# Sign test of the refined eigenvectors: coupling flag in place of a fixed threshold

A Trainium2 kernel in raw Bass, reviewed for correctness before it was run.

## The reference

~~~python
import numpy as np
import jax
import jax.numpy as jnp
def _softmax(x, axis=-1):
    return jax.nn.softmax(x, axis=axis)
def _gelu(x):
    return jax.nn.gelu(x, approximate=True)
def _silu(x):
    return jax.nn.silu(x)
def _sigmoid(x):
    return jax.nn.sigmoid(x)
def _layernorm(x, axis=-1, eps=1e-05):
    m = jnp.mean(x, axis=axis, keepdims=True)
    v = jnp.var(x, axis=axis, keepdims=True)
    return (x - m) / jnp.sqrt(v + eps)
def _scatter_add(tgt, idx, src, axis=0):
    return tgt.at[idx].add(src)
def _segment_sum(src, seg, n):
    return jax.ops.segment_sum(src, seg, n)
kernel_name = 'mk_adj_preln_d2_adj_r2_aa3cb6'
def setup_inputs(seed: int=0):
    np.random.seed(seed)
    _w = jnp.asarray
    def _rec_inputs():
        import jax
        import jax.numpy as jnp
        _gk = jax.random.key(seed)
        x = -0.0003929 + 0.9999 * jax.random.normal(jax.random.fold_in(_gk, 1), (128, 128, 128), jnp.float32)
        _w = (1.0 + jnp.arange(128, dtype=jnp.float32)) ** (-0.5)
        _w = _w / _w.mean()
        _pij = jnp.clip(0.125 * _w[:, None] * _w[None, :], 0.0, 1.0)
        _a = jax.random.uniform(jax.random.fold_in(_gk, 2), (128, 128)) < _pij
        _a = jnp.logical_or(_a, jnp.swapaxes(_a, -1, -2))
        _a = jnp.logical_or(_a, jnp.eye(128, dtype=bool))
        _af = _a.astype(jnp.float32)
        _d = jnp.maximum(_af.sum(-1), 1.0) ** (-0.5)
        _af = _af * _d[..., :, None] * _d[..., None, :]
        adj = _af
        return (x, adj)
    x, adj = _rec_inputs()
    def _L0_gnn_setup():
        import jax, jax.numpy as jnp
        import numpy as np
        B, N, D_IN, HID, D_OUT = (64, 512, 128, 128, 128)
        key = jax.random.key(seed)
        kf, ka, kw1, kw2 = jax.random.split(key, 4)
        features = jax.random.normal(kf, (B, N, D_IN), dtype=jnp.float32)
        A = jax.random.uniform(ka, (N, N), dtype=jnp.float32)
        A = 0.5 * (A + A.T)
        lim1 = float(np.sqrt(6.0 / (D_IN + HID)))
        lim2 = float(np.sqrt(6.0 / (HID + D_OUT)))
        W1 = jax.random.uniform(kw1, (D_IN, HID), minval=-lim1, maxval=lim1, dtype=jnp.float32)
        b1 = jnp.zeros((HID,), jnp.float32)
        W2 = jax.random.uniform(kw2, (HID, D_OUT), minval=-lim2, maxval=lim2, dtype=jnp.float32)
        b2 = jnp.zeros((D_OUT,), jnp.float32)
        return {'features': features, 'A': A, 'W1': W1, 'b1': b1, 'W2': W2, 'b2': b2}
    _L0_gnn_all = _L0_gnn_setup()
    _L0_gnn_in = {k: v for k, v in _L0_gnn_all.items() if k in ('W1', 'b1', 'W2', 'b2')}
    del _L0_gnn_all
    def _L1_gnn_setup():
        import jax, jax.numpy as jnp
        import numpy as np
        B, T, D, H = (64, 1024, 128, 128)
        MAX_SKIP = 4
        def _lstm_last(Wih, Whh, bih, bhh, xs):
            N, _, Hd = xs.shape
            bias = bih + bhh
            def step(carry, x_t):
                h, c = carry
                g = x_t @ Wih.T + h @ Whh.T + bias
                i, f, gg, o = jnp.split(g, 4, axis=-1)
                c = jax.nn.sigmoid(f) * c + jax.nn.sigmoid(i) * jnp.tanh(gg)
                h = jax.nn.sigmoid(o) * jnp.tanh(c)
                return ((h, c), None)
            init = (jnp.zeros((N, Hd), xs.dtype), jnp.zeros((N, Hd), xs.dtype))
            (h_last, _), _ = jax.lax.scan(step, init, jnp.swapaxes(xs, 0, 1))
            return h_last
        key = jax.random.key(seed)
        ks = jax.random.split(key, 8)
        s = 0.05
        x = jax.random.normal(ks[0], (B, T, D), jnp.float32)
        adj = jax.random.uniform(ks[1], (T, T), jnp.float32) / T
        Wg0 = jax.random.normal(ks[2], (D, H), jnp.float32) * s
        bg0 = jnp.zeros((H,), jnp.float32)
        Wg1 = jax.random.normal(ks[3], (H, H), jnp.float32) * s
        bg1 = jnp.zeros((H,), jnp.float32)
        Wih = jax.random.normal(ks[4], (MAX_SKIP, 4 * H, H), jnp.float32) * s
        Whh = jax.random.normal(ks[5], (MAX_SKIP, 4 * H, H), jnp.float32) * s
        bih = jax.random.normal(ks[6], (MAX_SKIP, 4 * H), jnp.float32) * s
        bhh = jax.random.normal(ks[7], (MAX_SKIP, 4 * H), jnp.float32) * s
        return dict(x=x, adj=adj, Wg0=Wg0, bg0=bg0, Wg1=Wg1, bg1=bg1, Wih=Wih, Whh=Whh, bih=bih, bhh=bhh)
    _L1_gnn_all = _L1_gnn_setup()
    _L1_gnn_in = {k: v for k, v in _L1_gnn_all.items() if k in ('Wg0', 'bg0', 'Wg1', 'bg1', 'Wih', 'Whh', 'bih', 'bhh')}
    del _L1_gnn_all
    return {'x': x, 'adj': adj, 'L0_gnn_W1': _L0_gnn_in['W1'], 'L0_gnn_b1': _L0_gnn_in['b1'], 'L0_gnn_W2': _L0_gnn_in['W2'], 'L0_gnn_b2': _L0_gnn_in['b2'], 'L1_gnn_Wg0': _L1_gnn_in['Wg0'], 'L1_gnn_bg0': _L1_gnn_in['bg0'], 'L1_gnn_Wg1': _L1_gnn_in['Wg1'], 'L1_gnn_bg1': _L1_gnn_in['bg1'], 'L1_gnn_Wih': _L1_gnn_in['Wih'], 'L1_gnn_Whh': _L1_gnn_in['Whh'], 'L1_gnn_bih': _L1_gnn_in['bih'], 'L1_gnn_bhh': _L1_gnn_in['bhh']}
def reference(x, adj, L0_gnn_W1, L0_gnn_b1, L0_gnn_W2, L0_gnn_b2, L1_gnn_Wg0, L1_gnn_bg0, L1_gnn_Wg1, L1_gnn_bg1, L1_gnn_Wih, L1_gnn_Whh, L1_gnn_bih, L1_gnn_bhh):
    import jax
    import jax.numpy as jnp
    def _L0_gnn_ref(features, A, W1, b1, W2, b2):
        import jax, jax.numpy as jnp
        import numpy as np
        B, N, D_IN, HID, D_OUT = (64, 512, 128, 128, 128)
        deg = jnp.sum(A, axis=0) + jnp.sum(A, axis=1) - jnp.diagonal(A)
        d_inv_sqrt = jnp.where(deg > 0, jax.lax.rsqrt(deg), 0.0)
        L = jnp.diag(deg) - A
        L_norm = d_inv_sqrt[:, None] * L * d_inv_sqrt[None, :]
        _, U = jnp.linalg.eigh(L_norm)
        agg = jnp.einsum('mn,bnd->bmd', U.T, features)
        h = jax.nn.relu(agg @ W1 + b1)
        out = h @ W2 + b2
        return jnp.einsum('nm,bmd->bnd', U, out)
    def _L1_gnn_ref(x, adj, Wg0, bg0, Wg1, bg1, Wih, Whh, bih, bhh):
        import jax, jax.numpy as jnp
        import numpy as np
        B, T, D, H = (64, 1024, 128, 128)
        MAX_SKIP = 4
        def _lstm_last(Wih, Whh, bih, bhh, xs):
            N, _, Hd = xs.shape
            bias = bih + bhh
            def step(carry, x_t):
                h, c = carry
                g = x_t @ Wih.T + h @ Whh.T + bias
                i, f, gg, o = jnp.split(g, 4, axis=-1)
                c = jax.nn.sigmoid(f) * c + jax.nn.sigmoid(i) * jnp.tanh(gg)
                h = jax.nn.sigmoid(o) * jnp.tanh(c)
                return ((h, c), None)
            init = (jnp.zeros((N, Hd), xs.dtype), jnp.zeros((N, Hd), xs.dtype))
            (h_last, _), _ = jax.lax.scan(step, init, jnp.swapaxes(xs, 0, 1))
            return h_last
        h = jax.nn.relu(jnp.einsum('ts,bsh->bth', adj, x @ Wg0 + bg0))
        h = jax.nn.relu(jnp.einsum('ts,bsh->bth', adj, h @ Wg1 + bg1))
        Bv, Tv, Hd = h.shape
        for p in range(1, MAX_SKIP + 1):
            nw = Tv // p
            wins = h[:, :nw * p, :].reshape(Bv * nw, p, Hd)
            last = _lstm_last(Wih[p - 1], Whh[p - 1], bih[p - 1], bhh[p - 1], wins)
            idx = jnp.arange(nw) * p + (p - 1)
            h = h.at[:, idx, :].set(last.reshape(Bv, nw, Hd))
        return h
    h = jnp.maximum(_layernorm(x, axis=-1), 0.0)
    x = x + _L0_gnn_ref(h, adj, L0_gnn_W1, L0_gnn_b1, L0_gnn_W2, L0_gnn_b2)
    h = jnp.maximum(_layernorm(x, axis=-1), 0.0)
    x = x + _L1_gnn_ref(h, adj, L1_gnn_Wg0, L1_gnn_bg0, L1_gnn_Wg1, L1_gnn_bg1, L1_gnn_Wih, L1_gnn_Whh, L1_gnn_bih, L1_gnn_bhh)
    return x
_drawn_inputs = setup_inputs
def setup_inputs(seed=0):
    import zlib
    import numpy as np
    out = dict(_drawn_inputs(seed))
    spreads = {'L0_gnn_b1': (0.0, 0.1),
     'L0_gnn_b2': (0.0, 0.1),
     'L1_gnn_bg0': (0.0, 0.8),
     'L1_gnn_bg1': (0.0, 0.8)}
    factors = {'L1_gnn_Wg0': 8.0,
     'L1_gnn_Wg1': 8.0,
     'L1_gnn_Wih': 8.0,
     'L1_gnn_Whh': 8.0,
     'L1_gnn_bih': 3.175,
     'L1_gnn_bhh': 3.223}
    for name, (base, spread) in spreads.items():
        noise = np.random.default_rng([zlib.crc32(name.encode()), seed]).standard_normal(out[name].shape)
        drawn = base * np.exp(spread * noise) if base else spread * noise
        out[name] = jnp.asarray(drawn.astype(out[name].dtype))
    for name, factor in factors.items():
        out[name] = (out[name] * factor).astype(out[name].dtype)
    return out
~~~

## The kernel before

This version passed the check below.

Parts that the change does not touch are left out, as marked.

~~~python
from contextlib import ExitStack
import concourse.bass as bass
from concourse import mybir
F32 = mybir.dt.float32
ALU = mybir.AluOpType
ACT = mybir.ActivationFunctionType
AX_X = mybir.AxisListType.X
N = 128
F = 16
LEAF = 16
LEVELS = 4
SPLITS = [[64], [32, 96], [16, 48, 80, 112]]
LANES = 2 * LEVELS
QR_SWEEPS = 16
DEFLATE = 8.0 * 2.0 ** -24
QR_EPS2 = (2.0 ** -24) ** 2
TINY = 1e-30
QR_PER = 88
CONTRARY = 2e-5
REGULAR = 1e-12
REFINES = 3
BATCH, D = 128, 128
GB = 4
STREAMS = 4
ROUNDS = BATCH // (GB * STREAMS)
GW = GB * D
SKIPS = 4
LN_EPS = 1e-5
GATE_I, GATE_F, GATE_G, GATE_O = range(4)
TWIST = N // 2
HALF = GW // 2
GROUPS = BATCH // GB
RING = 8
FIRST = ROUNDS // 2 * STREAMS * GB
CELLS = [(1, 0, 0, N // 2), (1, 0, N // 2, N // 2)] + [(p, j, 0, N // p) for p in range(2, SKIPS + 1) for j in range(p)]
class Tally:
    def __init__(self, sem, base=0):
        self.sem, self.base, self.n = sem, base, 0
    def did(self, ins):
        ins.then_inc(self.sem, 1)
        self.n += 1
        return self.n
    def last(self, eng):
        eng.wait_ge(self.sem, self.base + self.n)
def build(nc, t_in, out):
    with ExitStack() as ctx:
        def sb(name, shape, dt=F32):
            return ctx.enter_context(nc.sbuf_tensor(name, shape, dt))
        def sem(name):
            return ctx.enter_context(nc.semaphore(name))
        banks = [ctx.enter_context(nc.psum_tensor(f"bank{i}", [128, 512], F32)) for i in range(8)]
        adj = sb("adj", [N, N])
        ident = sb("ident", [N, N + 1])
        ones = sb("ones", [N, N])
        below = sb("below", [N, N + 1])
        iota_f = sb("iota_f", [N, N])
        iota_p = sb("iota_p", [N, 1])
        grid = sb("grid", [N, F])
        Lap = sb("Lap", [N, N])
        A = sb("A", [N, N])
        uB = sb("uB", [N, 2, N])
        UC = sb("UC", [N, N, 3])
        Um = UC[:, :, 2]
        wB = sb("wB", [N, N])
        sc = sb("sc", [N, 64])
# ... lines 66 to 70 left out
        PV = sb("PV", [N, 8 * GW])
        RC = sb("RC", [N, N * LANES])
        BIG = sb("BIG", [N, 8 * GW])
# ... lines 74 to 76 left out
        U = sb("U", [N, N])
        UT = sb("UT", [N, N])
        QT = sb("QT", [N, N])
        cnt = sb("cnt", [N, F])
        XG = sb("XG", [N, F])
# ... lines 82 to 84 left out
        EV = sb("EV", [N, LEVELS, N])
# ... lines 86 to 88 left out
        X = sb("X", [N, BATCH, D])
# ... lines 90 to 93 left out
        bias_nat = sb("bias_nat", [4 * SKIPS, 2, D])
        ahead = sb("ahead", [N, STREAMS * GW])
        act_scratch = sb("act_scratch", [N, 1])
        bias = sb("bias", [N, 4 * SKIPS])
# ... lines 98 to 100 left out
        G0 = sb("G0", [N, N])
        spare = sb("spare", [N, 16 * GW])
        w_nat = spare[:, 0:2 * SKIPS * 4 * D].rearrange("n (c p g h) -> n c p g h", c=2, p=SKIPS, g=4)
        X_CHUNKS = 4
# ... lines 105 to 126 left out
        PARTS = sum(2 for _, j, _, _ in CELLS if j)
        MIX, LIN, ZED, CONV, CELL = range(5)
        TURN = CELL + len(CELLS)
        ORDER = [(LIN, i) for i in range(STREAMS)]             + [(n, i) for slot in range(ZED, TURN + 1) for pair, n in (((0, 1), slot), ((2, 3), slot - 1))
               for i in pair if n > LIN] + [(TURN + 1, i) for i in range(STREAMS)] + [(TURN, i) for i in (2, 3)]
        NORM_AT = [c for c, (_, j, _, _) in enumerate(CELLS) if j][:GB]
# ... lines 133 to 153 left out
        rs_out = sem("rs_out")
        st1, st2, tw = sem("st1"), sem("st2"), sem("tw")
        pool_s = sem("pool_s")
        pool_q = sem("pool_q")
        stv = sem("stv")
        q_in = sem("q_in")
        q_pe = sem("q_pe")
        q_act = sem("q_act")
        stored = sem("stored")
        block = ctx.enter_context(nc.Block())
        STEPS = N - 1
        ST, DEN, SGE1, SGE, K3, NHP, PT, R, ACOL = range(10, 19)
        MU = 8
        HUM, HU, HV, HG = range(20, 24)
        def two_sigma(k):
            return sc[:, 24 + k % 2:25 + k % 2]
        def sign(k):
            return sc[:, 26 + k % 2:27 + k % 2]
        def half_x(k):
            return sc[:, 28 + k % 2:29 + k % 2]
        def live(k):
            return slice(k + 1, N)
        def S_(i):
            return sc[:, i:i + 1]
        d16, e16 = leaf[:, 0:16], leaf[:, 16:32]
        am = leaf[:, 32:48]
        tmp = leaf[:, 48:64]
        oh = leaf[:, 64:80]
        runs = [leaf2[:, 0:32], leaf2[:, 32:64]]
        pick = leaf2[:, 64:112].rearrange("p (c f) -> p c f", f=LEAF)
        sg = leaf[:, 96:160]
        rho, y16, we, we2, lift, ey, c16, gam, ne16, neg16 = (leaf3[:, c * LEAF:(c + 1) * LEAF] for c in range(10))
        SIG, T0, R_ = (pick[:, c, 0:1] for c in range(3))
        pieces = [BIG[:, c * GW:(c + 1) * GW] for c in range(8)] + [PV[:, c * GW:(c + 1) * GW] for c in range(8)] \
            + [spare[:, c * GW:(c + 1) * GW] for c in range(16)]
        gI, gF, gG, gO, cS, HS, tS, hS = ([pieces[STREAMS * c + i] for i in range(STREAMS)] for c in range(8))
        hs = [ahead[:, i * GW:(i + 1) * GW] for i in range(STREAMS)]
        gate_out = {GATE_I: gI, GATE_G: gG, GATE_F: gF, GATE_O: gO}
        mixS, linS, yS, zS = gF, gG, gO, cS
        z0S = gO
        hT = [BIG[:, (6 + c) * GW:(7 + c) * GW] for c in range(2)]
        ring = [spare[:, (8 + c) * GW:(9 + c) * GW] for c in range(RING)]
        Q1, QH, QA, QU, QI, QV = (ahead[:, c * N:(c + 1) * N] for c in range(6))
        QP = [ahead[:, (6 + c) * N:(7 + c) * N] for c in range(2)]
        QL = [ahead[:, (8 + c) * N:(9 + c) * N] for c in range(2)]
        DOUBLINGS = 6
        diag2 = BIG[:, 5 * GW:5 * GW + 2 * N]
        def squares_done(e):
            return 5 if e == 1 else 2 * e + 2
        def sum_done(e):
            return 2 * e + 5 if e < DOUBLINGS else 2 * DOUBLINGS + 4
        def powers_kept(e):
            return 6 if e == 1 else 3 * e + (2 if e < DOUBLINGS else 1)
        def sum_kept(e):
            return 2 if e == 0 else 3 * e + (6 if e < DOUBLINGS - 1 else 5 if e < DOUBLINGS else 3)
        def batches(v):
            return v.rearrange("p (b t) -> p b t", b=GB)
        def nodes(v):
            return v.rearrange("p (n b) -> p n b", b=GB)
        def window(v, p, j, w0, nw):
            first = w0 * p + j
            return nodes(v)[:, first:first + (nw - 1) * p + 1:p, :]
        bank = [[banks[2 * i + c % 2][:] for c in range(4)] for i in range(STREAMS)]
        def gate(i, q, T):
            return banks[2 * i + (q in (GATE_F, GATE_O))][:, HALF * (q in (GATE_G, GATE_O)):][:, 0:T]
        x_dram = t_in["x"].rearrange("b n d -> n b d")
        out_dram = out.rearrange("b n d -> n b d")
        STAT_LAG = 2
        def stat_at(k):
            return max(0, k - STAT_LAG) + sum(k > 10 * (e + 1) for e in range(BATCH - STEPS + STAT_LAG))
        @block.sync
        def _(sp):
            sp.dma_start(adj[:], t_in["adj"]).then_inc(adj_in, 16)
            for c in range(X_CHUNKS):
                r = slice(c * BATCH // X_CHUNKS, (c + 1) * BATCH // X_CHUNKS)
                sp.dma_start(X[:, r, :], x_dram[:, r, :]).then_inc(x_in[c], 16)
            for c, name in enumerate(("L1_gnn_Wih", "L1_gnn_Whh")):
                for p in range(SKIPS):
                    sp.dma_start(w_nat[:, c, p], t_in[name][p].rearrange("(g u) h -> u g h", g=4)).then_inc(weights_in, 16)
            for t, name in ((W1, "L0_gnn_W1"), (W2, "L0_gnn_W2"), (Wg0, "L1_gnn_Wg0"), (Wg1, "L1_gnn_Wg1")):
                sp.dma_start(t[:], t_in[name]).then_inc(weights_in, 16)
            for t, name in ((b2B, "L0_gnn_b2"), (bg0B, "L1_gnn_bg0"), (bg1B, "L1_gnn_bg1")):
                sp.dma_start(t[:], t_in[name].rearrange("(a d) -> a d", a=1).to_broadcast([N, D])).then_inc(weights_in, 16)
            sp.dma_start(b1[:], t_in["L0_gnn_b1"].rearrange("(d a) -> d a", a=1)).then_inc(weights_in, 16)
            for c, name in enumerate(("L1_gnn_bih", "L1_gnn_bhh")):
                sp.dma_start(bias_nat[:, c, :], t_in[name].rearrange("p (g u) -> (p g) u", g=4)).then_inc(weights_in, 16)
            for g in range(GROUPS):
                if g >= RING:
                    sp.wait_ge(x1_ready[g % STREAMS], (g - RING) // STREAMS + 1)
                sp.dma_start(batches(ring[g % RING]), x_dram[:, g * GB:(g + 1) * GB, :]).then_inc(ring_in[g % RING], 16)
            with nc.sync.Fori(0, ROUNDS) as it:
                for i in range(STREAMS):
                    b = bass.ds(it * (STREAMS * GB) + i * GB, GB)
# ... lines 247 to 250 left out
        def _(pool):
            p = Tally(consts)
            nc.gpsimd.memset(ones[:], 1.0).then_inc(pool_s, 1)
            pool.wait_ge(pool_s, 1)
            p.did(nc.gpsimd.affine_select(out=ident[:, 0:N], in_=ones[:], compare_op=ALU.is_equal, fill=0.0,
                                          base=0, pattern=[[-1, N]], channel_multiplier=1))
            p.did(nc.gpsimd.affine_select(out=below[:, 0:N], in_=ones[:], compare_op=ALU.is_gt, fill=0.0,
                                          base=0, pattern=[[-1, N]], channel_multiplier=1))
            p.did(nc.gpsimd.iota(iota_f[:], pattern=[[1, N]], base=0, channel_multiplier=0,
# ... lines 260 to 268 left out
            S = lambda i, n=1: sg[:, i:i + n]
# ... lines 270 to 278 left out
            TT = nc.gpsimd.tensor_tensor
            TS = nc.gpsimd.tensor_scalar
            with nc.gpsimd.Fori(0, QR_SWEEPS) as k:
# ... lines 282 to 290 left out
                op(TT(y16[:, 0:15], lift[:, 0:15], y16[:, 0:15], ALU.subtract))
                n_live = go(TS(tmp[:, 0:15], y16[:, 0:15], 0.0, None, ALU.is_gt))
                go(TS(runs[0][:, 0:14], y16[:, 1:15], 0.0, None, ALU.is_le))
                pool.wait_ge(pool_q, n_live)
# ... lines 295 to 358 left out
        def _(act):
# ... lines 360 to 462 left out
            def gates(it, c, i, qs):
                p, j, _, nw = CELLS[c]
                T = GB * nw
# ... lines 466 to 473 left out
            def cell_tanh(it, c, i):
                T = GB * CELLS[c][3]
# ... lines 476 to 508 left out
        B = [b[:, 0:N] for b in banks]
        M = [x[:] for x in m]
        @block.tensor
        def _(pe):
            n = [0]
            def mms(*jobs):
                n[0] += 1
                pe.wait_ge(to_pe, n[0])
# ... lines 517 to 522 left out
            def householder(k):
# ... lines 524 to 534 left out
                nc.tensor.matmul(banks[2][:, 0:1], A[:], u_c, start=True, stop=True).then_inc(p_ready, 1)
            mms((B[3], ones[:], M[0]))
            mms((B[3], M[6]))
            for k in range(LEAF):
                householder(k)
            mms((B[3], ones[:], M[2]))
            for k in range(LEAF, STEPS):
                householder(k)
            mms((B[3], ones[:], M[2]), (B[4], Um, Um))
            pe.wait_ge(q_in, 1)
            nc.tensor.transpose(B[3], Q1, ident[:, 0:N]).then_inc(q_pe, 1)
# ... lines 546 to 575 left out
            K = 4 * SKIPS
            nc.tensor.matmul(banks[0][:, N:N + K], bias_nat[:, 0, :], ident[0:K, 0:K], start=True, stop=False)
            nc.tensor.matmul(banks[0][:, N:N + K], bias_nat[:, 1, :], ident[0:K, 0:K],
                             start=False, stop=True).then_inc(small_turned, 1)
            pe.wait_ge(w_kept, 2 * SKIPS + 2)
            nc.tensor.matmul(banks[1][:, 0:N], bg0B[:], adjT[:], start=True, stop=True).then_inc(small_turned, 1)
            for c in range(2):
                pe.wait_ge(stv, c + 1)
                ins = nc.tensor.matmul(banks[6][:, 0:1], BIG[:, c * N:(c + 1) * N], ones[:, 0:1],
                                       start=(c == 0), stop=(c == 1))
            ins.then_inc(from_pe, 1)
            def turn(g):
                pe.wait_ge(normed, g + 1)
                if g >= 2:
                    pe.wait_ge(h_kept, g - 1)
                for b in range(GB):
                    last = nc.tensor.transpose(banks[g % 2][:, b * D:(b + 1) * D], hs[g % STREAMS][:, b * D:(b + 1) * D],
                                               ident[:, 0:N])
                last.then_inc(turned_h, 1)
            def first_product(g):
                pe.wait_ge(h_kept, g + 1)
                if g >= 2:
                    pe.wait_ge(first_kept, g - 1)
                for b in range(GB):
                    last = nc.tensor.matmul(banks[4 + g % 2][:, b * D:(b + 1) * D], hT[g % 2][:, b * D:(b + 1) * D], W1[:],
                                            start=True, stop=True)
                last.then_inc(first_ready, 1)
            for g in range(GROUPS + 1):
                if g < GROUPS:
                    turn(g)
                if g:
                    first_product(g - 1)
            pe.wait_ge(first_kept, GROUPS)
            def also(*jobs):
                for j in jobs:
                    last = nc.tensor.matmul(j[0], j[1], j[2], start=True, stop=True)
                last.then_inc(from_pe, 1)
            mms((banks[6][:, 0:1], sc[:, 30:31].to_broadcast([N, N]), ones[:, 0:1]))
            mms((B[3], V4[:, 0, :]))
            pe.wait_ge(q_act, sum_kept(DOUBLINGS) + 2)
            mms((B[4], QT[:], M[1]))
            also((B[7], M[1], QT[:]), (banks[2][:, 0:1], QT[:], sc[:, 31:32]))
            for r in range(REFINES):
                mms((B[3], Lap[:], U[:]))
                also((B[5], U[:], U[:]))
                mms((B[6], ones[:], V4[:, 1, :]))
                mms((B[4], U[:], M[0]))
                mms((B[1], ones[:], M[2]))
                if r == REFINES - 1:
                    mms((banks[0][:, 0:2 * N], ones[:], diag2))
                mms((B[3], UT[:], M[5]))
                also((B[2], M[5], UT[:]))
            mms((B[6], sc[:, 32:33].to_broadcast([N, N]), U[:]))
            also((banks[5][:, 0:1], U[:], sc[:, 32:33]))
            pe.wait_ge(eig_done, 1)
            for it in range(ROUNDS):
                for i in range(STREAMS):
                    g = it * STREAMS + i
                    for b in range(GB):
                        last = nc.tensor.matmul(bank[i][3 * it % 2][:, b * N:(b + 1) * N], X[:, g * GB + b, :], U[:],
                                                start=True, stop=True)
                    last.then_inc(hid_ready[i], 1)
                for i in range(STREAMS):
                    pe.wait_ge(relu_ready[i], it + 1)
                    if it:
                        pe.wait_ge(x1_ready[i], it)
                    for b in range(GB):
                        last = nc.tensor.matmul(bank[i][(3 * it + 1) % 2][:, b * D:(b + 1) * D],
                                                linS[i][:, b * N:(b + 1) * N], W2[:], start=True, stop=True)
                    last.then_inc(out_ready[i], 1)
                if it == 0:
                    pe.wait_ge(eig_done, 2)
                for i in range(STREAMS):
                    pe.wait_ge(out_kept[i], it + 1)
                    nc.tensor.matmul(bank[i][(3 * it + 2) % 2], UT[:], z0S[i], start=True, stop=True).then_inc(back_ready[i], 1)
            def mix(it, i, later):
                pe.wait_ge(h1_ready[i], it + 1)
                if later:
                    pe.wait_ge(acts_ready[i], it * len(CELLS))
                for b in range(GB):
                    last = nc.tensor.matmul(bank[i][0][:, b * N:(b + 1) * N], hs[i][:, b * D:(b + 1) * D], adjT[:],
                                            start=True, stop=True)
                last.then_inc(mix_ready[i], 1)
            def turn_back(it, i):
                pe.wait_ge(hidden_ready[i], it * len(CELLS) + len(CELLS))
                for b in range(GB):
                    last = nc.tensor.transpose(bank[i][1][:, b * D:(b + 1) * D], nodes(HS[i])[:, :, b],
                                               ident[:, 0:N])
                last.then_inc(turned_ready[i], 1)
            def lin(it, i):
                pe.wait_ge(mix_kept[i], it + 1)
                nc.tensor.matmul(bank[i][2], Wg0[:], mixS[i], start=True, stop=True).then_inc(lin_ready[i], 1)
            def zed(it, i):
                pe.wait_ge(y_ready[i], it + 1)
                for b in range(GB):
                    last = nc.tensor.matmul(bank[i][3][:, b * D:(b + 1) * D], yS[i][:, b * N:(b + 1) * N], Wg1[:],
# ... lines 672 to 679 left out
            def cell(it, c, i):
                p, j, w0, nw = CELLS[c]
                T = GB * nw
# ... lines 683 to 728 left out
        def _(dve):
            t = Tally(v_)
            V = nc.vector
# ... lines 732 to 745 left out
            I = ident[:, 0:N]
# ... lines 747 to 757 left out
            op(V.tensor_copy(M[1], B[3]))
            op(V.tensor_scalar(M[3], M[1], 0.0, None, ALU.is_gt))
            V.tensor_scalar(M[4], M[1], TINY, None, ALU.max).then_inc(rs_in, 1)
            dve.wait_ge(rs_in, 1)
# ... lines 762 to 782 left out
            def householder(k, before):
# ... lines 784 to 823 left out
                dve.wait_ge(p_ready, k + 1)
                n_r = step(V.scalar_tensor_tensor(out=S(R), in0=banks[2][:, 0:1], scalar=S(HV), in1=S(PT),
                                                  op0=ALU.mult, op1=ALU.add))
                n_nhp = step(V.scalar_tensor_tensor(out=S(NHP), in0=banks[2][:, 0:1], scalar=-1.0, in1=h_k,
                                                    op0=ALU.mult, op1=ALU.mult))
                dve.wait_ge(hv, n_r)
                V.scalar_tensor_tensor(out=x_c, in0=S(HG), scalar=S(K3), in1=S(R),
                                       op0=ALU.mult, op1=ALU.subtract).then_inc(x_ready, 1)
# ... lines 832 to 866 left out
            def go(ins):
                return t.did(ins)
            def tell(ins):
                ins.then_inc(to_pe, 1)
                asked[0] += 1
# ... lines 872 to 878 left out
            def told():
                dve.wait_ge(to_pe, asked[0])
            rows = tell(V.tensor_tensor(M[2], A[:], I, ALU.mult))
            op(V.scalar_tensor_tensor(out=QH, in0=hB[:], scalar=-1.0, in1=below[:, 0:N], op0=ALU.mult, op1=ALU.mult))
            hear(rows)
# ... lines 884 to 991 left out
            sturm(st1)
            below_j = [BIG[:, c * N:(c + 1) * N] for c in range(2)]
            n_b = [go(V.tensor_scalar(below_j[c], iota_f[:], cnt[:, c:c + 1], None, ALU.is_ge)) for c in range(2)]
            for f in range(2, F):
# ... lines 996 to 1019 left out
            GAM, ONE, DOWN, UP, ZD, ZU = (BIG[:, c * GW:(c + 1) * GW].rearrange("p (l n) -> p l n", l=LEVELS)
                                          for c in range(6))
            TWO = [slice(0, 2), slice(2, 4)]
            LEAST, NORM, INV = 56, 20, 24
            def twisted(sem):
# ... lines 1025 to 1044 left out
                s.last(dve)
                n_r = go(V.reciprocal(RC[:, (N - 1) * LANES:], PV[:, (N - 1) * LANES:N * LANES]))
                n_g, n_a, n_d, n_u, n_o, n_zd, n_zu, n_v = ([0] * LEVELS for _ in range(8))
                for l in range(LEVELS):
                    n_g[l] = go(V.scalar_tensor_tensor(out=GAM[:, l, :], in0=back[0][:, l, :], scalar=lam4[:, l:l + 1],
                                                       in1=fore[0][:, l, :], op0=ALU.add, op1=ALU.add))
                dve.wait_ge(v_, n_r)
                n_r = go(V.tensor_scalar(RC[:], RC[:], 1e15, -1e15, ALU.min, ALU.max))
                go(V.memset(DOWN[:, :, 0:1], 0.0))
                for h in TWO:
                    dve.wait_ge(v_, n_g[h.stop - 1])
                    n_g[h.start] = go(V.tensor_tensor(GAM[:, h, :], GAM[:, h, :], D4[:, h, :], ALU.subtract))
                for h in TWO:
                    dve.wait_ge(v_, n_g[h.start])
                    n_a[h.start] = go(V.scalar_tensor_tensor(out=ONE[:, h, :], in0=GAM[:, h, :], scalar=-1.0,
                                                             in1=GAM[:, h, :], op0=ALU.mult, op1=ALU.max))
                dve.wait_ge(v_, n_r)
                for h in TWO:
                    n_d[h.start] = go(V.tensor_tensor(DOWN[:, h, 1:N], EV[:, h, 0:N - 1], back[1][:, h, 1:N], ALU.mult))
                for h in TWO:
                    dve.wait_ge(v_, n_a[h.start])
                    n_a[h.start] = go(V.tensor_reduce(S(LEAST + h.start, 2), ONE[:, h, :], AX_X, ALU.min))
                for h in TWO:
                    n_u[h.start] = go(V.tensor_tensor(UP[:, h, :], EV[:, h, :], fore[1][:, h, :], ALU.mult))
                for l in range(LEVELS):
                    dve.wait_ge(v_, n_a[l // 2 * 2])
                    n_o[l] = go(V.tensor_scalar(ONE[:, l, :], ONE[:, l, :], S(LEAST + l), None, ALU.is_le))
                for l in range(LEVELS):
                    dve.wait_ge(v_, max(n_o[l], n_u[l // 2 * 2]))
                    n_zd[l] = go(V.tensor_tensor_scan(ZD[:, l, :], DOWN[:, l, :], ONE[:, l, :], 0.0, ALU.mult, ALU.add))
                    n_zu[l] = go(V.tensor_tensor_scan(ZU[:, l, ::-1], UP[:, l, ::-1], ONE[:, l, ::-1], 0.0,
                                                      ALU.mult, ALU.add))
                for h in TWO:
                    dve.wait_ge(v_, n_zu[h.stop - 1])
                    n_zd[h.start] = go(V.tensor_tensor(ZD[:, h, :], ZD[:, h, :], ZU[:, h, :], ALU.add))
                for h in TWO:
                    dve.wait_ge(v_, n_zd[h.start])
                    n_v[h.start] = go(V.tensor_tensor(V4[:, h, :], ZD[:, h, :], ONE[:, h, :], ALU.subtract))
                for l in range(LEVELS):
                    dve.wait_ge(v_, n_v[l // 2 * 2])
                    go(V.tensor_tensor_reduce(out=ZD[:, l, :], in0=V4[:, l, :], in1=V4[:, l, :], scale=1.0, scalar=0.0,
                                              op0=ALU.mult, op1=ALU.add, accum_out=S(NORM + l)))
                t.last(dve)
            twisted(tw)
            V.tensor_copy(S(41), S(NORM)).then_inc(rs_in, 1)
            n_31 = go(V.scalar_tensor_tensor(out=S(31), in0=ident[:, 64:65], scalar=wrow[:, 0, 64:65], in1=ident[:, 63:64],
                                             op0=ALU.mult, op1=ALU.add))
            largest = tell(V.tensor_tensor(S(30), lam4[:, 0:1], ident[:, N - 1:N], ALU.mult))
            CC, ZZ, LF, SIGN, LFA, LFB = 44, 47, 50, 54, 55, 40
            for l in range(LEVELS - 1):
                go(V.scalar_tensor_tensor(out=GAM[:, l, :], in0=V4[:, l + 1, :], scalar=-1.0, in1=V4[:, l + 1, :],
                                          op0=ALU.mult, op1=ALU.max))
            dve.wait_ge(rs_out, 2)
            op(V.reciprocal(S(INV, LEVELS), S(INV, LEVELS)))
            turned = tell(V.tensor_scalar(V4[:, 0, :], V4[:, 0, :], S(INV), None, ALU.mult))
            hear(largest)
            op(V.tensor_scalar(S(43), banks[6][:, 0:1], DEFLATE, None, ALU.mult))
            t.last(dve)
            hear(turned)
            dve.wait_ge(v_, n_31)
            first = tell(V.tensor_copy(M[1], B[3]))
            second = also()
            for l in range(LEVELS - 1):
                go(V.tensor_tensor_reduce(out=ONE[:, l, :], in0=V4[:, 0, :], in1=wrow[:, l, :], scale=1.0, scalar=0.0,
                                          op0=ALU.mult, op1=ALU.add, accum_out=S(CC + l)))
                go(V.tensor_tensor_reduce(out=GAM[:, l, :], in0=GAM[:, l, :], in1=wrow[:, 3 + l, :], scale=1.0, scalar=0.0,
                                          op0=ALU.mult, op1=ALU.add, accum_out=S(ZZ + l)))
            hear(first)
            n_mid, n_left, n_row, n_col = 0, 0, 0, 0
            for r in range(REFINES):
                final = r == REFINES - 1
                if r == 0:
                    lapped = tell(V.tensor_copy(U[:], B[4]))
                else:
                    hear(stepped)
                    lapped = tell(V.tensor_tensor(U[:], U[:], B[3], ALU.add))
                gram = also()
                told()
                squared = tell(V.tensor_tensor(V4[:, 1, :], U[:], U[:], ALU.mult))
                hear(second)
                if r == 0:
                    op(V.tensor_copy(UT[:], B[7]))
                    op(V.tensor_copy(S(32), banks[2][:, 0:1]))
                else:
                    op(V.tensor_tensor(UT[:], UT[:], B[2], ALU.add))
                hear(lapped)
                formed = tell(V.tensor_copy(M[0], B[3]))
                told()
                summed = tell(V.tensor_tensor(M[2], U[:], M[0], ALU.mult))
                hear(gram)
                n_4 = go(V.tensor_tensor(M[4], I, B[5], ALU.subtract))
                hear(squared)
                n_7 = go(V.reciprocal(M[7], B[6]))
                if final:
                    go(V.tensor_scalar(diag2[:, 0:N], I, S(LFA), None, ALU.mult))
                    signs = tell(V.tensor_scalar(diag2[:, N:2 * N], I, S(LFB), None, ALU.mult))
                hear(summed)
                dve.wait_ge(v_, n_7)
                n_l = go(V.tensor_tensor(M[6], B[1], M[7], ALU.mult))
                dve.wait_ge(v_, n_l)
                n_s = go(V.tensor_tensor_reduce(out=M[8], in0=M[6], in1=I, scale=1.0, scalar=0.0,
                                                op0=ALU.mult, op1=ALU.add, accum_out=S(52)))
                n_6 = go(V.tensor_tensor(M[7], M[4], M[6], ALU.mult))
                dve.wait_ge(v_, n_s)
                n_3 = go(V.tensor_scalar(M[3], M[6], S(52), None, ALU.subtract))
                dve.wait_ge(v_, n_6)
                n_6 = go(V.tensor_tensor(M[7], M[7], B[4], ALU.add))
                dve.wait_ge(v_, n_3)
                n_8 = go(V.tensor_tensor(M[8], M[3], M[3], ALU.mult))
                dve.wait_ge(v_, n_6)
                n_6 = go(V.tensor_tensor(M[7], M[7], M[3], ALU.mult))
                dve.wait_ge(v_, n_8)
                n_8 = go(V.tensor_scalar(M[8], M[8], REGULAR, None, ALU.add))
                dve.wait_ge(v_, n_6)
                n_6 = go(V.scalar_tensor_tensor(out=M[7], in0=M[4], scalar=0.5 * REGULAR, in1=M[7],
                                                op0=ALU.mult, op1=ALU.add))
                dve.wait_ge(v_, n_8)
                op(V.reciprocal(M[8], M[8]))
                stepped = tell(V.tensor_tensor(M[5], M[7], M[8], ALU.mult))
                second = also()
                if r == 0:
                    op(V.tensor_tensor(S(ZZ, 3), S(ZZ, 3), S(INV + 1, 3), ALU.mult))
                    go(V.tensor_scalar(S(ZZ, 3), S(ZZ, 3), S(43), None, ALU.is_le))
                    go(V.tensor_scalar(S(CC, 3), S(CC, 3), 0.0, None, ALU.is_lt))
                    go(V.tensor_scalar(S(LF), V4[:, 0, 0:1], 0.0, None, ALU.is_gt))
                    op(V.tensor_scalar(S(LF + 1), V4[:, 0, 0:1], 0.0, None, ALU.is_lt))
                    for l in (2, 1, 0):
                        op(V.tensor_scalar(S(LF, 2), S(LF, 2), S(CC + l), None, ALU.subtract))
                        op(V.tensor_scalar(S(LF, 2), S(LF, 2), S(ZZ + l), S(CC + l), ALU.mult, ALU.add))
                    go(V.tensor_tensor(S(LFB), S(LF), S(LF + 1), ALU.subtract))
                    op(V.scalar_tensor_tensor(out=S(LFA), in0=S(LF), scalar=-1.0, in1=S(LF + 1),
                                              op0=ALU.add, op1=ALU.add))
                elif final:
                    hear(signs)
                    n_a = go(V.tensor_copy(M[9], banks[0][:, 0:N]))
                    dve.wait_ge(leaf_sign, 1)
                    go(V.scalar_tensor_tensor(out=S(SIGN), in0=S(LFB), scalar=sg[:, 0:1], in1=S(LFA),
                                              op0=ALU.mult, op1=ALU.add))
                    dve.wait_ge(v_, n_a)
                    op(V.scalar_tensor_tensor(out=M[9], in0=banks[0][:, N:2 * N], scalar=sg[:, 0:1], in1=M[9],
                                              op0=ALU.mult, op1=ALU.add))
            hear(stepped)
            by_row = tell(V.tensor_tensor(U[:], U[:], B[3], ALU.add))
            by_col = also()
            told()
            n_u = go(V.tensor_tensor(M[0], U[:], M[9], ALU.mult))
            hear(second)
            op(V.tensor_tensor(UT[:], UT[:], B[2], ALU.add))
            n_w = go(V.tensor_scalar(M[1], UT[:], S(SIGN), None, ALU.mult))
            hear(by_row)
            n_r = go(V.tensor_tensor(M[2], B[6], M[9], ALU.mult))
            hear(by_col)
            n_c = go(V.tensor_tensor(S(53), banks[5][:, 0:1], S(SIGN), ALU.mult))
            dve.wait_ge(v_, n_r)
            n_r = go(V.tensor_scalar(M[2], M[2], CONTRARY, -2.0, ALU.is_gt, ALU.mult))
            dve.wait_ge(v_, n_c)
            n_c = go(V.tensor_scalar(S(53), S(53), CONTRARY, -2.0, ALU.is_gt, ALU.mult))
            dve.wait_ge(v_, n_r)
            V.scalar_tensor_tensor(out=U[:], in0=M[2], scalar=1.0, in1=M[0], op0=ALU.add, op1=ALU.mult).then_inc(eig_done, 1)
            dve.wait_ge(v_, n_c)
            op(V.tensor_scalar(S(53), S(53), 1.0, None, ALU.add))
            V.tensor_scalar(UT[:], M[1], S(53), None, ALU.mult).then_inc(eig_done, 1)
            dve.wait_ge(eig_done, 2)
            dve.wait_ge(w_kept, 2 * SKIPS + 3)
            def group(it, i):
                return bass.ds(it * (STREAMS * GB) + i * GB, GB)
            def statistics(it, i):
                dve.wait_ge(x1_ready[i], it + 1)
                for b in range(GB):
                    at = it * (STREAMS * GB) + i * GB + b
                    V.bn_stats(stats[:, at, :], X[:, at, :]).then_inc(stats_done, 1)
            for it in range(ROUNDS):
                if it == ROUNDS - 2:
                    dve.wait_ge(stats_done, 3 * BATCH + FIRST)
                    variance(slice(0, FIRST))
                elif it == ROUNDS - 1:
                    dve.wait_ge(ln_var, 2)
                    dve.wait_ge(ln_dev, 2)
                    inverse(slice(0, FIRST))
                elif it:
                    statistics(it - 1, 0)
                    statistics(it - 1, 1)
                for i in range(STREAMS):
                    dve.wait_ge(out_ready[i], it + 1)
                    V.tensor_tensor(batches(z0S[i]), batches(bank[i][(3 * it + 1) % 2]),
                                    b2B[:].unsqueeze(1).to_broadcast([N, GB, D]), ALU.add).then_inc(out_kept[i], 1)
                if 0 < it < ROUNDS - 2:
                    statistics(it - 1, 2)
                    statistics(it - 1, 3)
                for i in range(STREAMS):
                    g = it * STREAMS + i
                    dve.wait_ge(back_ready[i], it + 1)
                    dve.wait_ge(ring_in[g % RING], 16 * (g // RING + 1))
                    V.tensor_tensor(X[:, g * GB:(g + 1) * GB, :], batches(ring[g % RING]),
                                    batches(bank[i][(3 * it + 2) % 2]), ALU.add).then_inc(x1_ready[i], 1)
            def cell(it, c, i):
                p, j, _, nw = CELLS[c]
                T = GB * nw
                dve.wait_ge(acts_ready[i], it * len(CELLS) + c + 1)
                if j == 0:
                    V.tensor_tensor(cS[i][:, 0:T], gI[i][:, 0:T], gG[i][:, 0:T], ALU.mult).then_inc(cell_ready[i], 1)
                    return
                parts = it * PARTS + sum(2 for _, jj, _, _ in CELLS[:c] if jj)
# ... lines 1248 to 1251 left out
            def hidden(it, c, i):
                p, j, w0, nw = CELLS[c]
                T = GB * nw
# ... lines 1255 to 1308 left out
_INS = ['x', 'adj', 'L0_gnn_W1', 'L0_gnn_b1', 'L0_gnn_W2', 'L0_gnn_b2', 'L1_gnn_Wg0', 'L1_gnn_bg0', 'L1_gnn_Wg1',
        'L1_gnn_bg1', 'L1_gnn_Wih', 'L1_gnn_Whh', 'L1_gnn_bih', 'L1_gnn_bhh']
_OUTS = [((BATCH, N, D), 'float32')]
def kernel(**inputs):
# ... lines 1313 to 1318 left out
    for name in _INS:
        a = _np.ascontiguousarray(inputs[name])
        arrays[f"in_{name}"] = a
        args[name] = nc.dram_tensor(f"in_{name}", a.shape, _mybir.dt.from_np(a.dtype), kind="ExternalInput").ap()
    o = nc.dram_tensor("out_0", _OUTS[0][0], F32, kind="ExternalOutput").ap()
# ... lines 1324 to 1327 left out
~~~

## The change

The refined eigenvectors must carry the signs of the divide-and-conquer reference, so each is projected on the top-level coupling vector and flipped when the projection contradicts the chosen sign. The change replaces the fixed threshold `CONTRARY` with a flag, `LINKED`, which says whether the eigenvector is coupled across the top split under the deflation tolerance already in use. The flag is broadcast along rows by a third diagonal block in the existing ones-matmul. It then masks both the row test and the column test, which compare against zero.

~~~diff
--- before.py
+++ after.py
@@ -15,9 +15,8 @@
 DEFLATE = 8.0 * 2.0 ** -24
 QR_EPS2 = (2.0 ** -24) ** 2
 TINY = 1e-30
 QR_PER = 88
-CONTRARY = 2e-5
 REGULAR = 1e-12
 REFINES = 3
 BATCH, D = 128, 128
 GB = 4
@@ -196,9 +195,9 @@
         Q1, QH, QA, QU, QI, QV = (ahead[:, c * N:(c + 1) * N] for c in range(6))
         QP = [ahead[:, (6 + c) * N:(7 + c) * N] for c in range(2)]
         QL = [ahead[:, (8 + c) * N:(9 + c) * N] for c in range(2)]
         DOUBLINGS = 6
-        diag2 = BIG[:, 5 * GW:5 * GW + 2 * N]
+        diag3 = BIG[:, 5 * GW:5 * GW + 3 * N]
         def squares_done(e):
             return 5 if e == 1 else 2 * e + 2
         def sum_done(e):
             return 2 * e + 5 if e < DOUBLINGS else 2 * DOUBLINGS + 4
@@ -621,9 +620,9 @@
                 mms((B[6], ones[:], V4[:, 1, :]))
                 mms((B[4], U[:], M[0]))
                 mms((B[1], ones[:], M[2]))
                 if r == REFINES - 1:
-                    mms((banks[0][:, 0:2 * N], ones[:], diag2))
+                    mms((banks[0][:, 0:3 * N], ones[:], diag3))
                 mms((B[3], UT[:], M[5]))
                 also((B[2], M[5], UT[:]))
             mms((B[6], sc[:, 32:33].to_broadcast([N, N]), U[:]))
             also((banks[5][:, 0:1], U[:], sc[:, 32:33]))
@@ -1089,9 +1088,9 @@
             V.tensor_copy(S(41), S(NORM)).then_inc(rs_in, 1)
             n_31 = go(V.scalar_tensor_tensor(out=S(31), in0=ident[:, 64:65], scalar=wrow[:, 0, 64:65], in1=ident[:, 63:64],
                                              op0=ALU.mult, op1=ALU.add))
             largest = tell(V.tensor_tensor(S(30), lam4[:, 0:1], ident[:, N - 1:N], ALU.mult))
-            CC, ZZ, LF, SIGN, LFA, LFB = 44, 47, 50, 54, 55, 40
+            CC, ZZ, LINKED, LF, SIGN, LFA, LFB, TEST = 44, 47, 37, 50, 54, 55, 40, 38
             for l in range(LEVELS - 1):
                 go(V.scalar_tensor_tensor(out=GAM[:, l, :], in0=V4[:, l + 1, :], scalar=-1.0, in1=V4[:, l + 1, :],
                                           op0=ALU.mult, op1=ALU.max))
             dve.wait_ge(rs_out, 2)
@@ -1135,10 +1134,11 @@
                 n_4 = go(V.tensor_tensor(M[4], I, B[5], ALU.subtract))
                 hear(squared)
                 n_7 = go(V.reciprocal(M[7], B[6]))
                 if final:
-                    go(V.tensor_scalar(diag2[:, 0:N], I, S(LFA), None, ALU.mult))
-                    signs = tell(V.tensor_scalar(diag2[:, N:2 * N], I, S(LFB), None, ALU.mult))
+                    go(V.tensor_scalar(diag3[:, 2 * N:3 * N], I, S(LINKED), None, ALU.mult))
+                    go(V.tensor_scalar(diag3[:, 0:N], I, S(LFA), None, ALU.mult))
+                    signs = tell(V.tensor_scalar(diag3[:, N:2 * N], I, S(LFB), None, ALU.mult))
                 hear(summed)
                 dve.wait_ge(v_, n_7)
                 n_l = go(V.tensor_tensor(M[6], B[1], M[7], ALU.mult))
                 dve.wait_ge(v_, n_l)
@@ -1163,8 +1163,9 @@
                 stepped = tell(V.tensor_tensor(M[5], M[7], M[8], ALU.mult))
                 second = also()
                 if r == 0:
                     op(V.tensor_tensor(S(ZZ, 3), S(ZZ, 3), S(INV + 1, 3), ALU.mult))
+                    op(V.tensor_scalar(S(LINKED), S(ZZ), S(43), None, ALU.is_gt))
                     go(V.tensor_scalar(S(ZZ, 3), S(ZZ, 3), S(43), None, ALU.is_le))
                     go(V.tensor_scalar(S(CC, 3), S(CC, 3), 0.0, None, ALU.is_lt))
                     go(V.tensor_scalar(S(LF), V4[:, 0, 0:1], 0.0, None, ALU.is_gt))
                     op(V.tensor_scalar(S(LF + 1), V4[:, 0, 0:1], 0.0, None, ALU.is_lt))
@@ -1182,8 +1183,10 @@
                                               op0=ALU.mult, op1=ALU.add))
                     dve.wait_ge(v_, n_a)
                     op(V.scalar_tensor_tensor(out=M[9], in0=banks[0][:, N:2 * N], scalar=sg[:, 0:1], in1=M[9],
                                               op0=ALU.mult, op1=ALU.add))
+                    go(V.tensor_tensor(S(TEST), S(SIGN), S(LINKED), ALU.mult))
+                    op(V.tensor_tensor(M[8], banks[0][:, 2 * N:3 * N], M[9], ALU.mult))
             hear(stepped)
             by_row = tell(V.tensor_tensor(U[:], U[:], B[3], ALU.add))
             by_col = also()
             told()
@@ -1191,15 +1194,15 @@
             hear(second)
             op(V.tensor_tensor(UT[:], UT[:], B[2], ALU.add))
             n_w = go(V.tensor_scalar(M[1], UT[:], S(SIGN), None, ALU.mult))
             hear(by_row)
-            n_r = go(V.tensor_tensor(M[2], B[6], M[9], ALU.mult))
+            n_r = go(V.tensor_tensor(M[2], B[6], M[8], ALU.mult))
             hear(by_col)
-            n_c = go(V.tensor_tensor(S(53), banks[5][:, 0:1], S(SIGN), ALU.mult))
+            n_c = go(V.tensor_tensor(S(53), banks[5][:, 0:1], S(TEST), ALU.mult))
             dve.wait_ge(v_, n_r)
-            n_r = go(V.tensor_scalar(M[2], M[2], CONTRARY, -2.0, ALU.is_gt, ALU.mult))
+            n_r = go(V.tensor_scalar(M[2], M[2], 0.0, -2.0, ALU.is_gt, ALU.mult))
             dve.wait_ge(v_, n_c)
-            n_c = go(V.tensor_scalar(S(53), S(53), CONTRARY, -2.0, ALU.is_gt, ALU.mult))
+            n_c = go(V.tensor_scalar(S(53), S(53), 0.0, -2.0, ALU.is_gt, ALU.mult))
             dve.wait_ge(v_, n_r)
             V.scalar_tensor_tensor(out=U[:], in0=M[2], scalar=1.0, in1=M[0], op0=ALU.add, op1=ALU.mult).then_inc(eig_done, 1)
             dve.wait_ge(v_, n_c)
             op(V.tensor_scalar(S(53), S(53), 1.0, None, ALU.add))
~~~

## The check

The check is the build for the chip, then a run in the instruction-level simulator with its race detector on. The run must end, and the outputs must be finite and agree with the reference within bounds. The ways it can end:

A. it passes
B. a data race: two accesses to the same memory (SBUF, PSUM or DRAM) that nothing orders, a PSUM bank conflict among them
C. a semaphore race: a wait that different increments can meet, or an increment or clear that is not ordered with a wait and can change what the wait sees
D. deadlock or hang: instructions wait on each other for ever, whether the build finds the cycle, the simulator stops, or the run times out
E. NaN or inf turns up in an output or on the way
F. wrong values: finite, but they differ from the reference by more than the check allows
G. a read of memory that was never written or still holds another tile's data, or an access out of bounds
H. the build refuses the kernel: no space, an operand or instruction that the hardware rules do not allow, or a check of the builder such as low-precision accumulation
I. the chip stops the program with an error

## The review, before the run

**PSUM bank 0.** The product grows to `banks[0][:, 0:3 * N]`, which is 384 fp32 columns or 1536 bytes. That fits one 2 KiB bank and stays under 512 columns. It is a single `start=True, stop=True` group.

Earlier users of bank 0 (`turn`, the bias columns) end before the refinement, behind `pe.wait_ge(first_kept, GROUPS)`. DVE reads the new third after `hear(signs)`. The next PE write to the bank is the first product of round 0, behind `pe.wait_ge(eig_done, 1)`. The new read is an `op`, used throughout as a completed step, and it precedes that increment. While DVE reads bank 0, PE works in banks 3 and 2.

**diag3.** It covers `BIG[:, 5*GW : 5*GW+384]`, inside the 512-column piece that held `ZU`. `twisted` ends with `t.last(dve)`, and `hT` begins at piece 6. Later writes to piece 5 as `mixS[1]` come long after this product.

Two blocks are written with `go` and the last with `tell`, so PE waits only on the `tell`. The old `diag2` had the same shape (one `go`, then `tell`) and passed, so a later DVE completion covers the earlier ones.

**PE/DVE protocol.** No `tell` or `mms` is added, so the order squared, formed, summed, signs, stepped is unchanged. The extra `v_` increments go through `Tally`, so later `n_*` values shift with them.

**M[8].** Its last reader is `stepped = tell(V.tensor_tensor(M[5], M[7], M[8], ALU.mult))`. Before the overwrite, DVE waits for `n_a`, issued after `stepped`, and then completes the `M[9]` step, so the reuse is ordered. PE never reads `M[8]`. The read in `n_r` follows a completed `op`.

**Columns 37 and 38.** They overlap no visible use: 8, 10–18, 20–32, 40, 41, 43–59. Hidden lines could use 33–39, but such a use would have to stay live through the refinement to matter.

`LINKED` is formed after `ZZ` is scaled by `INV` and before `ZZ` becomes a flag, with an `op` on both sides. `S(43)` was completed earlier. `TEST` reads `SIGN` after the `op` on `M[9]`, and is itself completed by the `op` on `M[8]`. Every new operand is written before it is read.

**Instruction rules.** The new DVE product has one PSUM input. The scalar comparisons mirror forms already accepted. `ones` times a diagonal of 0/1 reproduces the flag exactly.

**Numerics, the least trusted place.** For a linked vector, `SIGN` already comes from the sign of the coupling projection of `V4`. The test only acts when the refined `U` disagrees.

- Unlinked vectors have a projection near the deflation tolerance. With a coupling entry of roughly 0.05–0.1, that is a few 1e-6. The old 2e-5 bound would not have flipped them either, so masking should change nothing.
- For linked vectors, the versions differ only on a contrary projection between 0 and 2e-5. Weakly coupled vectors should lie near the spectrum's edges, where gaps are wide, so fp32 noise in `U` and `QT` should be about 1e-6 or less. That is below the smallest linked projection, though not by a large factor.
- The flag is taken from the child level. If a deflated value were taken for a linked one, the mask would apply to the wrong vector, and the old threshold could repair a case that the new mask skips. Edge values move by about the coupling squared, so this is unlikely.

A wrong sign would matter, because the ReLU between the two transforms makes the output depend on it. That would appear as finite wrong values. No infinite or NaN source is added.

Chances: A 81%, B 4%, C 1%, D 1%, E 1%, F 10%, G 1%, H 1%, I 0%.

Forecast: A.

## The result

The version passed the check.

## An earlier try

An earlier version of this change failed with a data race:

~~~text
RaceCondition: Single-core race (core 0)
WRITE(sc) without proper synchronization with prior op READ(sc) which is DVE instruction #3897, but this WRITE is only synchronized with DVE instructions through #3896.
Prior Instruction I-14627 : DVE TensorScalarPtr wait:S[v_]>=178 out=[dt.float32@sc_set+37:[[64, 128], [1, 1]]] in=[dt.float32@sc_set+47:[[64, 128], [1, 1]], dt.float32@sc_set+43:[[64, 128], [1, 1]]] op0=AluOpType.is_gt reverse0=False op1=AluOpType.bypass reverse1=False apply_transpose=False is_tensor_scalar_addr=False is_scalar_tensor_tensor=False is_tensor_tensor_scan=False negate_second_output=False  update:S[v_]++1
Current Instruction I-14628 : DVE TensorScalarPtr out=[dt.float32@sc_set+47:[[64, 128], [1, 3]]] in=[dt.float32@sc_set+47:[[64, 128], [1, 3]], dt.float32@sc_set+43:[[64, 128], [1, 1]]] op0=AluOpType.is_le reverse0=False op1=AluOpType.bypass reverse1=False apply_transpose=False is_tensor_scalar_addr=False is_scalar_tensor_tensor=False is_tensor_tensor_scan=False negate_second_output=False  update:S[v_]++1
~~~

From that version to this one:

~~~diff
--- before.py
+++ after.py
@@ -1158,19 +1158,19 @@
                 dve.wait_ge(v_, n_6)
                 n_6 = go(V.scalar_tensor_tensor(out=M[7], in0=M[4], scalar=0.5 * REGULAR, in1=M[7],
                                                 op0=ALU.mult, op1=ALU.add))
                 dve.wait_ge(v_, n_8)
                 op(V.reciprocal(M[8], M[8]))
                 stepped = tell(V.tensor_tensor(M[5], M[7], M[8], ALU.mult))
                 second = also()
                 if r == 0:
                     op(V.tensor_tensor(S(ZZ, 3), S(ZZ, 3), S(INV + 1, 3), ALU.mult))
-                    go(V.tensor_scalar(S(LINKED), S(ZZ), S(43), None, ALU.is_gt))
+                    op(V.tensor_scalar(S(LINKED), S(ZZ), S(43), None, ALU.is_gt))
                     go(V.tensor_scalar(S(ZZ, 3), S(ZZ, 3), S(43), None, ALU.is_le))
                     go(V.tensor_scalar(S(CC, 3), S(CC, 3), 0.0, None, ALU.is_lt))
                     go(V.tensor_scalar(S(LF), V4[:, 0, 0:1], 0.0, None, ALU.is_gt))
                     op(V.tensor_scalar(S(LF + 1), V4[:, 0, 0:1], 0.0, None, ALU.is_lt))
                     for l in (2, 1, 0):
                         op(V.tensor_scalar(S(LF, 2), S(LF, 2), S(CC + l), None, ALU.subtract))
                         op(V.tensor_scalar(S(LF, 2), S(LF, 2), S(ZZ + l), S(CC + l), ALU.mult, ALU.add))
                     go(V.tensor_tensor(S(LFB), S(LF), S(LF + 1), ALU.subtract))
                     op(V.scalar_tensor_tensor(out=S(LFA), in0=S(LF), scalar=-1.0, in1=S(LF + 1),
~~~

## Which parts matter

Each of these was run through the same check:

- the change without its part at lines 19 to 19 (from `CONTRARY = 2e-5`) of the kernel before: passed the check

## Why

**The read of `ZZ` beside its overwrite.** This is the place where a one-word slip is known to fail.

`LINKED` reads column 47 (`ZZ`). The next instruction, `go(V.tensor_scalar(S(ZZ, 3), S(ZZ, 3), S(43), None, ALU.is_le))`, overwrites columns 47 to 49. Both run on DVE.

The earlier try issued the `LINKED` instruction with `go`. The detector reported "WRITE(sc) without proper synchronization with prior op READ(sc)". It added that the write was "only synchronized with DVE instructions through #3896", while the read was #3897. Program order on one engine did not count.

The printed read carries `wait:S[v_]>=178` and the printed write carries no wait. This agrees with `op` placing a wait behind its own instruction and `go` placing none, though their definitions are partly left out. `op` on `LINKED` is the only difference shown between the two versions, and it removed the race.

**Its position.** `LINKED` must stand after the scaling by `S(INV + 1, 3)` and before the `is_le`. There it is the exact complement of the level-0 deflation flag. One line lower it would compare a 0/1 flag with the tolerance, and the mask would be roughly reversed (not run).

**`M[8]` used again.** Its earlier reader is `stepped = tell(V.tensor_tensor(M[5], M[7], M[8], ALU.mult))`, which increments `to_pe`. The overwrite, `op(V.tensor_tensor(M[8], banks[0][:, 2 * N:3 * N], M[9], ALU.mult))`, comes after `dve.wait_ge(v_, n_a)` and after the `op` on `M[9]`, both issued later than `stepped`. The tool's wording "through #3896" indicates that the detector takes a wait on a later DVE instruction to cover the earlier ones. Had the `M[9]` step been a `go`, the read of `M[9]` would have had nothing behind it (not run).

**`diag3`.** Two `go` writes are followed by the `tell` that PE waits for, and the same covering rule holds. The view takes 384 of the 512 columns of piece 5, so `hT` at piece 6 is untouched. Moving the `LINKED` block after the `tell` would have let PE read it early (not run).

**Bank 0.** 384 fp32 columns are 1536 bytes, below one 2 KiB bank. The group is one product, though the flags that `mms` gives it are in left-out lines. DVE reads it after `hear(signs)`, and PE next writes the bank behind `pe.wait_ge(eig_done, 1)`. The `op` on `M[8]` precedes that increment.

**The masks.** An unlinked vector gives 0 in `M[8]` or `TEST`. `0 > 0` is false, so its factor is 1, with no threshold needed.

**The removed constant.** The run that kept `CONTRARY = 2e-5` also passed, so removing that line does not decide the result.

**What stays open.** The pass shows the signs came out right enough for the checked inputs. It does not show how close any linked projection came to zero, nor whether other inputs would flip through noise. Whether hidden lines name columns 37 and 38 cannot be read from the shown code; the pass shows only that no such use did harm here.

## On a chip

The sign test now has no margin around zero for linked vectors, so rounding on a chip that differs from the simulator could flip a vector whose projection is tiny; nothing shown measures that. The Trainium skill's VectorE page says that the drain between Vector instructions does not make a same-engine read-after-write safe, so the explicit waits before dependent reads matter there too; it gives no measurement for the overwrite-after-read order that the earlier try lacked.

## The review in hindsight

The forecast was right. The deciding step was "`LINKED` is formed after `ZZ` is scaled by `INV` and before `ZZ` becomes a flag, with an `op` on both sides." The earlier try, with `go` in that place, raced exactly there.

The review passed over the spot in one sentence. It filed it under write-before-read ("Every new operand is written before it is read") and never said that the second `op` protects a read from the in-place overwrite that follows. It named numerics as the least trusted place, while the only failure shown for this change was that ordering.

Its argument that a later DVE completion covers earlier ones rested on the old `diag2` having passed. The tool's "through #3896" supports it more directly. Its sizes for noise and projections ("about 1e-6 or less", "a few 1e-6") are estimates that no run confirms.

## What to carry to other kernels

When a new instruction reads a buffer that a following instruction overwrites in place, check for a wait between the two even if both run on the same engine; the race detector here rejected the pair without one. In code with a waiting and a non-waiting issue helper, read each inserted line for both directions: what it must wait for, and what must now wait for it. When a flag is derived from a value that is later turned into a flag itself, check on which side of that overwrite the new line stands.
